# A change to a kernel

A Trainium2 kernel in raw Bass for eight cores. Each change is traced through the code before it is run; then its result is given, and at the end why.

## The inputs

The reference program's inputs, by name, type and shape, before any split over the cores:

~~~text
L0_attn_x: float32 [2, 2048, 256]
L0_attn_wq: float32 [256, 256]
L0_attn_bq: float32 [256]
L0_attn_wu: float32 [256, 256]
L0_attn_bu: float32 [256]
L0_ffn_ln_gamma: float32 [256]
L0_ffn_ln_beta: float32 [256]
L0_ffn_fc1_q: int32 [256, 1024]
L0_ffn_fc1_scales: float32 [2, 1024]
L0_ffn_fc1_bias: float32 [1024]
L0_ffn_fc2_q: int32 [1024, 256]
L0_ffn_fc2_scales: float32 [8, 256]
L0_ffn_fc2_bias: float32 [256]
~~~

## The kernel

This version passes the check below. Parts that the changes do not touch are left out, as marked.

~~~python
from contextlib import ExitStack
import numpy as np
import concourse.bass as bass
import concourse.mybir as mybir
F32 = mybir.dt.float32
F32R = mybir.dt.float32r
I32 = mybir.dt.int32
ALU = mybir.AluOpType
ACT = mybir.ActivationFunctionType
AX = mybir.AxisListType
NCORES = 8
P = 128
EMB = 256
HD = 16
CH = EMB // HD
ROWS = 512
GROUPS = ROWS // P
EH = EMB // P
PLACES = CH // EH
F = 1024
FC = F // P
EPS = 1e-5
SCALE = float(EMB) ** -0.5
BOUND_LIMIT = 60.0
EXACT_INTEGER = 4096.0
LARGEST_EXP = 85.0
RSQRT_GUESS = float(0x5F3759DF + 0x40000000 - 0x00400000)
QT = 512
QS = P * CH // QT
VW = 32
K_ROWS = 4 * HD
COPIES = P // K_ROWS
LATER = GROUPS - 1
WARM = (8, 7, 18)
REST_STEPS = (22, 7)
RING = 6
SCORE_SLOTS = 3
CHUNKS = GROUPS * CH
HALVES = 2 * CHUNKS
NEWTON = 3
FC1_UNITS = [("fc1", f, k) for f in range(FC) for k in range(EH)]
FC2_UNITS = [("fc2", h, f) for h in range(EH) for f in range(FC)]
UNITS = [("keys", 1), ("keys", 2), ("turn_h", 0), ("turn_h", 1), ("turn_q", 0), ("turn_q", 1), ("keys", 3)]\
    + FC1_UNITS[:3] + [("tops",)] + FC1_UNITS[3:] + [("turn_x", 0), ("turn_x", 1)] + FC2_UNITS
EARLIEST = {("keys", 1): 1, ("keys", 2): 3, ("turn_h", 0): 5, ("tops",): 13}
SIDE = len(UNITS)
INDEX = {unit: n for n, unit in enumerate(UNITS)}
PROJECT_FROM = 4
def pe_order():
    steps = [(range(0, 2), False, range(0), False)]
    for t in range(CHUNKS):
        steps.append((range(min(2 * t + 2, HALVES), min(2 * t + 4, HALVES)), True, range(t, t + 1), False))
    return steps
STEPS = pe_order()
def side_order():
    places, unit, projected = {}, 0, 0
    for i, (halves, before, chunks, behind) in enumerate(STEPS):
        for behind_chunks, wanted, weighed in ((False, before, chunks.start), (True, behind, chunks.stop)):
            g, c = divmod(weighed - 1, CH)
            if not wanted or not 0 < weighed < CHUNKS or (c < 1 and g) or c > CH - 2:
                continue
            if projected < g and c >= PROJECT_FROM:
                places[i, behind_chunks] = ("project", projected), weighed - 1, halves.stop - 1
                projected += 1
            elif unit < SIDE and weighed >= EARLIEST.get(UNITS[unit], 0):
                places[i, behind_chunks] = UNITS[unit], weighed - 1, halves.stop - 1
                unit += 1
    assert unit == SIDE and projected == GROUPS - 1
    return places
SIDE_PLACES = side_order()
SIDE_AT = {unit: weighed for unit, weighed, _ in SIDE_PLACES.values() if unit in INDEX}
SCORED_AT = {unit: half for unit, _, half in SIDE_PLACES.values()}
ORDER_OF_SIDES = [unit for unit, _, _ in SIDE_PLACES.values()]
SIDES_BEFORE_PROJECT = [ORDER_OF_SIDES.index(("project", g)) - g for g in range(GROUPS - 1)]
HEAD_OF_SIDE = [SIDE_AT[unit] // CH for unit in UNITS]
WEIGHED_BEFORE = {n: chunks.start for halves, _, chunks, _ in STEPS for n in halves}
for n in range(RING, HALVES):
    assert (n - RING) // 2 < WEIGHED_BEFORE[n]
def build_program():
    nc = bass.Bass("TRN2", target_bir_lowering=False, num_devices=NCORES)
    def dram(name, shape, dt=F32, kind="ExternalInput"):
        return nc.dram_tensor(name, shape, dt, kind=kind).ap()
    n_columns = 5 * EH + FC + FC * EH + EH * FC
    x_rows = dram("x_rows", [P, GROUPS, EMB])
    x_cols = dram("x_cols", [P, GROUPS, EH * P])
# ... lines 86 to 90 left out
    bq_row = dram("bq_row", [1, EMB])
    bq_rows = dram("bq_rows", [P, EMB])
    out_cols = dram("out_cols", [EH, P, ROWS], kind="ExternalOutput")
    with ExitStack() as ctx:
        def sb(name, shape, dt=F32):
            return ctx.enter_context(nc.sbuf_tensor(name, shape, dt))
        def sem(name):
            return ctx.enter_context(nc.semaphore(name))
        with ExitStack() as early:
            w1_again = early.enter_context(nc.sbuf_tensor("w1_again", [P, EH * F], I32))
            w2_again = early.enter_context(nc.sbuf_tensor("w2_again", [P, FC * EMB], I32))
            w_lo = early.enter_context(nc.sbuf_tensor("w_lo", [P, FC * EMB], F32R))
            w1_int = early.enter_context(nc.sbuf_tensor("w1_int", [P, EH * F], I32))
            w2_int = early.enter_context(nc.sbuf_tensor("w2_int", [P, FC * EMB], I32))
            key_rows = early.enter_context(nc.sbuf_tensor("key_rows", [P, CH, 2 * COPIES, 2, HD], F32R))
            query_rows = early.enter_context(nc.sbuf_tensor("query_rows", [P, CH, 2, 2, HD], F32R))
            q0_hi = early.enter_context(nc.sbuf_tensor("q0_hi", [P, CH, HD], F32R))
            q0_lo = early.enter_context(nc.sbuf_tensor("q0_lo", [P, CH, HD], F32R))
# ... lines 109 to 111 left out
        keys = sb("keys", [P, GROUPS, CH, P], F32R)
        queries = sb("queries", [P, GROUPS, PLACES, P], F32R)
        values = sb("values", [P, GROUPS, CH, VW])
        x_in = sb("x_in", [P, GROUPS, EMB])
        xT = sb("xT", [P, GROUPS, EH, P])
# ... lines 117 to 122 left out
        wq_sb = sb("wq_sb", [P, EH, EMB])
# ... lines 124 to 127 left out
        bq_sb = sb("bq_sb", [1, EMB])
        q_hi = sb("q_hi", [P, LATER, EH, P], F32R)
        q_lo = sb("q_lo", [P, LATER, EH, P], F32R)
        q_rows = sb("q_rows", [P, GROUPS, EMB])
# ... lines 132 to 139 left out
        ident = sb("ident", [P, P])
# ... lines 141 to 157 left out
        rden = sb("rden", [P, QT // VW])
        res = sb("res", [P, 2, EH, P])
        acc_T = sb("acc_T", [P, QT])
        attn = sb("attn", [P, EH, P])
        attn_T = sb("attn_T", [P, EH, P])
        minus_ones = attn[:, 0, :]
        minus_w_sum = acc_T[:, 0:EMB]
        minus_w_sum_by_place = attn_T[:, :, :].rearrange("p h n -> p (h n)")
        bq_bc = acc_T[:, EMB:2 * EMB]
        y_tanh = [y_tanh_sb[:, b, :] for b in range(2)]
        y = [y_sb[:, b, :] for b in range(2)]
        s_cols = hT[:, :, :].rearrange("p h n -> p (h n)").rearrange("p (g h n) -> p g h n", h=EH, n=P)
        half_max = q_hi[:, 0, 0, :].bitcast(F32).rearrange("p (t h) -> p t h", h=2)
# ... lines 171 to 177 left out
        def column(n):
            nonlocal at
            at += n
            return cols[:, at - n:at]
# ... lines 182 to 185 left out
        scores_ps = ctx.enter_context(nc.psum_tensor("scores", [P, SCORE_SLOTS * 2 * QT], F32))
        accs_ps = ctx.enter_context(nc.psum_tensor("accs", [P, 2 * QT], F32))
        score_ps = [scores_ps[:, i * 2 * QT:(i + 1) * 2 * QT] for i in range(SCORE_SLOTS)]
        acc_ps = [accs_ps[:, 0:QT], accs_ps[:, QT:2 * QT]]
        bank = [scores_ps[:, i * QT:(i + 1) * QT] for i in range(2 * SCORE_SLOTS)]
        x_loaded = [sem("x_first_loaded"), sem("x_rest_loaded")]
# ... lines 192 to 195 left out
        bq_loaded = sem("bq_loaded")
        bq_rows_loaded = sem("bq_rows_loaded")
        ident_ready = sem("ident_ready")
        ones_ready = sem("ones_ready")
        ones_r_ready = sem("ones_r_ready")
        value_ones_ready = sem("value_ones_ready")
        x0_cols_loaded = sem("x0_cols_loaded")
        x_cols_loaded = sem("x_cols_loaded")
        minus_ones_ready = sem("minus_ones_ready")
        w_sum_in_psum = sem("w_sum_in_psum")
        bq_in_psum = sem("bq_in_psum")
        w_sum_by_place = sem("w_sum_by_place")
        w_sum_saved = sem("w_sum_saved")
        raw_in_psum = sem("raw_in_psum")
        raw_saved = sem("raw_saved")
        first_centred = sem("first_centred")
        centred = sem("centred")
        ln_step = [sem("ln_first_step"), sem("ln_rest_step")]
        xn_ready = sem("xn_ready")
        hn_ready = sem("hn_ready")
        q_rows_ready = sem("q_rows_ready")
        q0_hi_ready = sem("q0_hi_ready")
        q0_lo_ready = sem("q0_lo_ready")
        key_hi_spread = [sem("key_hi_first_spread"), sem("key_hi_rest_spread")]
        key_lo_spread = [sem("key_lo_first_spread"), sem("key_lo_rest_spread")]
# ... lines 221 to 223 left out
        key_bank_turned = sem("key_bank_turned")
        queries0_ready = sem("queries0_ready")
        keys0_ready = sem("keys0_ready")
# ... lines 227 to 277 left out
        def rows_of(g):
            return slice(g * P, (g + 1) * P)
        def side_count(again, unit):
            return SIDE + (FC1_UNITS + FC2_UNITS).index(unit) + 1 if again else INDEX[unit] + 1
        def group_count(again, g):
            return again * GROUPS + g
        def shift_rows(g):
            return (y_hi if g < 2 else y_lo)[0:2, (g % 2) * FC // 2:(g % 2 + 1) * FC // 2, :]\
                .rearrange("r f n -> r (f n)").rearrange("r (c b n) -> r b c n", b=COPIES, n=P)
        STACKS = 2 * COPIES * 4
        def s_place(g, h):
            return acc_ps[g % 2][:, h * P:(h + 1) * P] if g < GROUPS - 1 else bank[h][:, 0:P]
        query_bank = [bank[4], bank[5]]
        key_bank = [bank[2], acc_ps[1], acc_ps[1], acc_ps[1]]
        raw_ps = [bank[0][:, 0:EMB], acc_ps[0][:, 0:EMB], acc_ps[0][:, EMB:2 * EMB], acc_ps[1][:, 0:EMB]]
        w_sum_ps, bq_ps, top0_ps = bank[1][:, 0:EMB], bank[3][:, EMB:2 * EMB], bank[3][:, 0:P]
        FIRST_KEYS, REST_KEYS = slice(0, 4), slice(4, CH)
        def spread_keys(part, which):
            return key_rows[:, which, :, part, :]
        def spread_queries(part, half):
            return query_rows[:, half * CH // 2:(half + 1) * CH // 2, part, :, :]
        def row_part(part, which):
            n = which.stop - which.start
            return (q0_hi, q0_lo)[part][:, which, :].bitcast(F32).unsqueeze(2).to_broadcast([P, n, 2 * COPIES, HD])
        @block.sync
        def _(sp):
            sp.dma_start(x_in[:, 0, :], x_rows[:, 0, :]).then_inc(x_loaded[0], 16)
            sp.dma_start(wq_sb[:, :, :], wq_t).then_inc(wq_loaded, 16)
            sp.dma_start(x_in[:, 1:GROUPS, :], x_rows[:, 1:GROUPS, :]).then_inc(x_loaded[1], 16)
            sp.wait_ge(x_loaded[1], 16)
            sp.dma_start(bq_bc, bq_rows).then_inc(bq_rows_loaded, 16)
            sp.dma_start(cols[:, :], columns).then_inc(cols_loaded, 16)
            sp.dma_start(w1_int[:, :], fc1_q).then_inc(w_loaded[0], 16)
            sp.dma_start(w2_int[:, :], fc2_q).then_inc(w_loaded[1], 16)
            sp.dma_start(wu_sb[:, :, :], wu_t).then_inc(late_loaded, 16)
            def stack(g, part, key_place, query_place):
                flat = part[:, g - 1, :, :].bitcast(F32)
                for copy in range(COPIES):
                    for place in key_place:
                        start = copy * K_ROWS + place * HD
                        sp.dma_start(keys[start:start + HD, g, :, :].bitcast(F32)
                                     .rearrange("d (c h) n -> d c (h n)", h=EH),
                                     flat.rearrange("p h n -> p (h n)")).then_inc(stacked[g], 16)
                    for place in query_place:
                        start = copy * K_ROWS + place * HD
                        sp.dma_start(queries[start:start + HD, g, :, :].bitcast(F32), flat[:, copy, :])\
                            .then_inc(stacked[g], 16)
            for g in range(1, GROUPS):
                sp.wait_ge(q_hi_ready, 1 if g < LATER else 2)
                stack(g, q_hi, (0, 2), (0, 1))
                sp.wait_ge(q_lo_ready, 1 if g < LATER else 2)
                stack(g, q_lo, (1, 3), (2, 3))
            def store(again):
                for g in range(GROUPS):
                    if g < GROUPS - 1:
                        sp.wait_ge(res_ready, again * (GROUPS - 1) + g + 1)
                    else:
                        sp.wait_ge(last_res_ready, EH * (again + 1))
                    sp.dma_start(out_cols[:, :, rows_of(g)].rearrange("h p n -> p h n"), res[:, g % 2, :, :])\
                        .then_inc(stored[g % 2], 16)
            def stack_shift(row, tile):
                for half, shifts in enumerate((y_hi, y_lo)):
                    sp.dma_start(shifts[row:row + 1, :, :].bitcast(F32).rearrange("p f n -> p (f n)"),
                                 tile[half * CHUNKS // 2:(half + 1) * CHUNKS // 2, :].bitcast(F32)).then_inc(shift_stacked, 16)
            store(0)
            sp.wait_ge(wide_ready, 1)
            is_wide = sp.value_load(wide[0:1, 0:1])
            for b in range(2):
                sp.wait_ge(stored[b], 16 * GROUPS // 2)
            with sp.If(is_wide):
                sp.dma_start(w1_again[:, :], fc1_q).then_inc(w_loaded[0], 16)
                sp.dma_start(w2_again[:, :], fc2_q).then_inc(w_loaded[1], 16)
                sp.wait_ge(neg_ready, 2)
                stack_shift(0, neg_hi)
                stack_shift(1, neg_lo)
                store(1)
                for b in range(2):
                    sp.wait_ge(stored[b], 2 * 16 * GROUPS // 2)
        @block.gpsimd
        def _(pool):
# ... lines 358 to 361 left out
            pool.affine_select(out=ident[:, :], in_=ident[:, :], compare_op=ALU.not_equal, fill=1.0,
                               base=0, pattern=[[-1, P]], channel_multiplier=1).then_inc(ident_ready, 1)
            pool.memset(values[:, :, :, HD:VW], 1.0).then_inc(value_ones_ready, 1)
            pool.wait_ge(ones_ready, 1)
            pool.tensor_scalar(ones_r[:, :], ones[0:2, :], 1.0, 0.0, ALU.mult, ALU.add).then_inc(ones_r_ready, 1)
            def square(g):
                pool.wait_ge(values_ready, g + 1)
                pool.tensor_tensor(q_sq[:, g, :].rearrange("p (c d) -> p c d", d=HD), values[:, g, :, 0:HD],
                                   values[:, g, :, 0:HD], ALU.mult).then_inc(q_sq_ready, 1)
            def round_weights(n):
                pool.wait_ge(w_loaded[n], 16)
                pool.tensor_scalar((w1_hi, w2_hi)[n][:, :], (w1_int, w2_int)[n][:, :], -128.0, 1.0,
                                   ALU.add, ALU.mult).then_inc(w_hi_ready, 1)
            pool.wait_ge(q0_hi_ready, 1)
            for half in range(2):
                pool.tensor_scalar(spread_queries(0, half), q0_hi[:, half * CH // 2:(half + 1) * CH // 2, :].bitcast(F32).unsqueeze(2)
                                   .to_broadcast([P, CH // 2, 2, HD]), 1.0, 0.0, ALU.mult, ALU.add).then_inc(query_hi_spread, 1)
            pool.wait_ge(own_diag_ready, 1)
            pool.tensor_scalar(spread_keys(0, REST_KEYS), row_part(0, REST_KEYS), 1.0, 0.0, ALU.mult, ALU.add)\
                .then_inc(key_hi_spread[1], 1)
            round_weights(0)
            for g in range(1, GROUPS):
                pool.wait_ge(q_rows_ready, g)
                pool.tensor_copy(values[:, g, :, 0:HD].rearrange("p (c h) d -> p h c d", h=EH),
                                 q_rows[:, g, :].rearrange("p (h d c) -> p h c d", h=EH, d=HD)).then_inc(values_ready, 1)
                square(g)
            for h in range(EH):
                pool.wait_ge(side_free, side_count(0, ("turn_h", h)))
                pool.tensor_scalar(hT_hi[:, h, :], hT[:, h, :], 1.0, 0.0, ALU.mult, ALU.add).then_inc(hT_hi_ready, 1)
                pool.wait_ge(hT_hi_ready, h + 1)
                pool.tensor_tensor(hT_lo[:, h, :], hT[:, h, :], hT_hi[:, h, :].bitcast(F32), ALU.subtract)\
                    .then_inc(hT_lo_ready, 1)
            round_weights(1)
            def feed_forward(again):
                for f in range(FC):
                    n = again * FC + f
                    pool.wait_ge(y_ready, n + 1)
                    pool.tensor_scalar(y_hi[:, f, :], y[f % 2], 1.0, 0.0, ALU.mult, ALU.add).then_inc(y_hi_ready, 1)
                    pool.wait_ge(y_hi_ready, n + 1)
                    pool.tensor_tensor(y_lo[:, f, :], y[f % 2], y_hi[:, f, :].bitcast(F32), ALU.subtract)\
# ... lines 402 to 410 left out
            def finish(again):
                for g in range(GROUPS - 1):
                    n = group_count(again, g)
                    pool.wait_ge(s_saved, EH * (n + 1))
                    if again * 2 + g >= 2:
                        pool.wait_ge(stored[g % 2], 16 * (again * 2 + g // 2))
                    pool.tensor_tensor(res[:, g % 2, :, :], s_cols[:, g, :, :], gate[:, :, rows_of(g)], ALU.mult)\
                        .then_inc(gated, 1)
                    pool.wait_ge(gated, again * (GROUPS - 1) + g + 1)
                    pool.tensor_tensor(res[:, g % 2, :, :], res[:, g % 2, :, :], xT[:, g, :, :], ALU.add)\
                        .then_inc(res_ready, 1)
            feed_forward(0)
            pool.wait_ge(gate_ready, GROUPS)
            pool.wait_ge(x_cols_loaded, 16)
            pool.wait_ge(late_loaded, 16)
            finish(0)
            pool.wait_ge(wide_ready, 1)
            is_wide = pool.value_load(wide[0:1, 0:1])
            with pool.If(is_wide):
                feed_forward(1)
                pool.wait_ge(gate_ready, 2 * GROUPS)
                finish(1)
        @block.scalar
        def _(act):
            act.dma_start(xT[:, 0, :, :].rearrange("p h n -> p (h n)"), x_cols[:, 0, :]).then_inc(x0_cols_loaded, 16)
            act.dma_start(bq_sb[:, :], bq_row).then_inc(bq_loaded, 16)
            act.dma_start(xT[:, 1:GROUPS, :, :].rearrange("p g h n -> p g (h n)"), x_cols[:, 1:GROUPS, :]).then_inc(x_cols_loaded, 16)
            act.wait_ge(ones_ready, 1)
            act.activation(warm_exp[:, :], ones[:, 0:1], ACT.Exp)
            act.wait_ge(w_sum_in_psum, 1)
            act.activation(minus_w_sum_by_place.rearrange("p (c h d) -> p c h d", h=EH, d=HD),
                           w_sum_ps.rearrange("p (h d c) -> p c h d", h=EH, d=HD), ACT.Copy).then_inc(w_sum_by_place, 1)
            act.activation(minus_w_sum, w_sum_ps, ACT.Copy).then_inc(w_sum_saved, 1)
            act.wait_ge(q0_hi_ready, 1)
            act.activation(spread_keys(0, FIRST_KEYS), row_part(0, FIRST_KEYS), ACT.Copy).then_inc(key_hi_spread[0], 1)
            act.wait_ge(values_ready, 1)
            act.activation(q_sq[:, 0, :].rearrange("p (c d) -> p c d", d=HD), values[:, 0, :, 0:HD], ACT.Square)\
                .then_inc(q_sq_ready, 1)
            act.wait_ge(q0_lo_ready, 1)
            for half in range(2):
                act.activation(spread_queries(1, half), q0_lo[:, half * CH // 2:(half + 1) * CH // 2, :].bitcast(F32).unsqueeze(2)
                               .to_broadcast([P, CH // 2, 2, HD]), ACT.Copy).then_inc(query_lo_spread, 1)
            act.wait_ge(raw_in_psum, 3)
            act.activation(q_rows[:, 1:3, :].rearrange("p g e -> p (g e)"), acc_ps[0], ACT.Copy).then_inc(raw_saved, 1)
            for i in range(2):
                act.wait_ge(query_bank_turned, i + 1)
                act.activation(queries[:, 0, i * 4:(i + 1) * 4, :].rearrange("p c n -> p (c n)"), query_bank[i], ACT.Copy)\
                    .then_inc(queries0_ready, 1)
            def tanh(again, f):
                n = again * FC + f
                act.wait_ge(side_free, side_count(again, ("fc1", f, EH - 1)))
                if n >= 2:
                    act.wait_ge(y_ready, n - 1)
                act.activation(y_tanh[f % 2], y_pre[:, f % 3, :], ACT.Tanh, scale=0.5).then_inc(y_tanh_ready, 1)
            def exp_u(again, h):
                act.wait_ge(clamped_ready, again * EH + h + 1)
                act.activation(gate_den[:, h, :], gate_den[:, h, :], ACT.Exp, scale=-1.0).then_inc(exp_u_ready, 1)
            def exponential(again, n):
                g = n // (2 * CH)
                if not again and n % (2 * CH) == 0:
                    act.wait_ge(shift_ready, min(g, 1) + 1)
                act.wait_ge(scored, again * HALVES + n + 1)
                act.activation(ring[:, n % RING, :], score_ps[n % SCORE_SLOTS], ACT.Exp,
                               bias=0.0 if again else shift[:, g:g + 1], scale=SCALE).then_inc(exped, 1)
            for n in range(HALVES):
                exponential(0, n)
                for f in range(FC):
                    if n == SCORED_AT["fc1", f, 1]:
                        tanh(0, f)
                for h in range(EH):
                    if n == SCORED_AT["fc2", h, FC - 1] + 2:
                        exp_u(0, h)
            act.wait_ge(wide_ready, 1)
            is_wide = act.value_load(wide[0:1, 0:1])
            with act.If(is_wide):
                for f in range(FC):
                    tanh(1, f)
                for h in range(EH):
                    exp_u(1, h)
                for n in range(HALVES):
                    exponential(1, n)
        @block.vector
        def _(dve):
# ... lines 494 to 526 left out
            def centre_first():
                dve.wait_ge(raw_in_psum, 1)
                dve.wait_ge(w_sum_by_place, 1)
                dve.scalar_tensor_tensor(out=q_rows[:, 0, :].rearrange(flat_by_place, h=EH, d=HD),
                                         in0=minus_w_sum_by_place.rearrange(flat_by_place, h=EH, d=HD), scalar=ln_mv[:, 0, 0:1],
                                         in1=raw_ps[0].rearrange(by_place, h=EH, d=HD),
                                         op0=ALU.mult, op1=ALU.add).then_inc(first_centred, 1)
            def centre(g, raw):
                dve.scalar_tensor_tensor(out=q_rows[:, g, :], in0=minus_w_sum, scalar=ln_mv[:, g, 0:1], in1=raw,
                                         op0=ALU.mult, op1=ALU.add).then_inc(centred, 1)
            def scaled(out):
                return dve.scalar_tensor_tensor(out=out.rearrange(rows_by_place, h=EH),
                                                in0=q_rows[:, 0, :].rearrange(flat_by_place, h=EH, d=HD),
                                                scalar=ln_rstd[:, 0:1], in1=bq_ps.rearrange(by_place, h=EH, d=HD),
                                                op0=ALU.mult, op1=ALU.add)
            def first_norm():
                step = ln_step[0]
                dve.wait_ge(x_loaded[0], 16)
                dve.bn_stats(stats[:, 0, :], x_in[:, 0, :]).then_inc(step, 1)
                dve.wait_ge(step, 1)
                dve.bn_aggr(ln_mv[:, 0, :], stats[:, 0, :]).then_inc(step, 1)
                dve.wait_ge(step, 2)
                dve.tensor_scalar(ln_half[:, 0:1], ln_mv[:, 0, 1:2], EPS, -0.5, ALU.add, ALU.mult).then_inc(step, 1)
                for _ in inverse_deviation(step, 3, 0, 1):
                    pass
            def rest_norm():
                step = ln_step[1]
                dve.wait_ge(x_loaded[1], 16)
                for g in range(1, GROUPS):
                    dve.bn_stats(stats[:, g, :], x_in[:, g, :]).then_inc(step, 1)
                    yield
                for g in range(1, GROUPS):
                    dve.wait_ge(step, g)
                    dve.bn_aggr(ln_mv[:, g, :], stats[:, g, :]).then_inc(step, 1)
                    yield
                dve.wait_ge(step, 2 * LATER)
                dve.wait_ge(w_sum_saved, 1)
                dve.wait_ge(raw_in_psum, GROUPS)
                centre(3, raw_ps[3])
                yield
                dve.wait_ge(raw_saved, 1)
                for g in range(1, 3):
                    centre(g, q_rows[:, g, :])
                    yield
                dve.tensor_scalar(ln_half[:, 1:GROUPS], ln_mv[:, 1:GROUPS, 1], EPS, -0.5, ALU.add, ALU.mult).then_inc(step, 1)
                yield
                dve.tensor_scalar(ln_half[:, GROUPS:2 * GROUPS], ln_mv[:, :, 1], -0.5 * (1.0 + EPS), -0.5 * EPS * EPS,
                                  ALU.mult, ALU.add).then_inc(step, 1)
                yield
                yield from inverse_deviation(step, 2 * LATER + 2, 1, 2 * GROUPS)
                dve.wait_ge(step, 2 * LATER + 2 + 2 + 3 * NEWTON)
                dve.wait_ge(bq_rows_loaded, 16)
                for g in range(1, GROUPS):
                    dve.wait_ge(centred, LATER)
                    dve.scalar_tensor_tensor(out=q_rows[:, g, :], in0=q_rows[:, g, :], scalar=ln_rstd[:, g:g + 1], in1=bq_bc,
                                             op0=ALU.mult, op1=ALU.add).then_inc(q_rows_ready, 1)
                    yield
                yield from normalise_rows(hn, GROUPS, hn_ready)
                yield from normalise_rows(xn, 0, xn_ready)
            def normalise_rows(dst, first, done):
                for g in range(GROUPS):
                    dve.tensor_scalar(dst[:, g, :], x_in[:, g, :], ln_mv[:, g, 0:1], ln_rstd[:, first + g:first + g + 1],
                                      ALU.subtract, ALU.mult).then_inc(done, 1)
                    yield
            def lengths(g):
                dve.wait_ge(q_sq_ready, g + 1)
                dve.tensor_reduce(length2[:, g, :], q_sq[:, g, :].rearrange("p (c d) -> p c d", d=HD), AX.X, ALU.add)\
                    .then_inc(length2_ready, 1)
            def own_tops(first, last):
                dve.wait_ge(length2_ready, last)
                dve.tensor_reduce(own_top[:, first:last], length2[:, first:last, :], AX.X, ALU.max).then_inc(own_top_ready, 1)
                dve.wait_ge(own_top_ready, min(first, 1) + 1)
                for g in range(first, last):
                    dve.tensor_scalar(own_diag[:, max(g - 1, 0), :], ident[:, :], own_top[:, g:g + 1], None, ALU.mult)\
                        .then_inc(own_diag_ready, 1)
            def head_shifts(first, last, source):
                dve.tensor_reduce(head_top[:, first:last], source.rearrange("p (g n) -> p g n", n=P), AX.X, ALU.max)\
                    .then_inc(head_top_ready, 1)
                dve.wait_ge(head_top_ready, min(first, 1) + 1)
                dve.tensor_scalar(shift[:, first:last], head_top[:, first:last], -SCALE, None, ALU.mult)\
                    .then_inc(shift_ready, 1)
# ... lines 608 to 617 left out
            dve.tensor_tensor(q0_lo[:, :, :], values[:, 0, :, 0:HD], q0_hi[:, :, :].bitcast(F32), ALU.subtract)\
                .then_inc(q0_lo_ready, 1)
            dve.wait_ge(q0_lo_ready, 1)
            dve.tensor_copy(spread_keys(1, FIRST_KEYS), row_part(1, FIRST_KEYS)).then_inc(key_lo_spread[0], 1)
            lengths(0)
            dve.wait_ge(ident_ready, 2)
            own_tops(0, 1)
            dve.wait_ge(key_bank_turned, 1)
            dve.tensor_copy(keys[:, 0, FIRST_KEYS, :].rearrange("p c n -> p (c n)"), key_bank[0]).then_inc(keys0_ready, 1)
            dve.wait_ge(tops_in_psum, 1)
            head_shifts(0, 1, top0_ps)
            dve.tensor_copy(spread_keys(1, REST_KEYS), row_part(1, REST_KEYS)).then_inc(key_lo_spread[1], 1)
            for _ in range(REST_STEPS[0]):
                next(rest)
            def bank_of(again, unit):
                return acc_ps[1 if again else (HEAD_OF_SIDE[INDEX[unit]] + 1) % 2]
            def save_keys0(i):
                dve.wait_ge(side_in_psum, side_count(0, ("keys", i)))
                dve.tensor_copy(keys[:, 0, i * 4:(i + 1) * 4, :].rearrange("p c n -> p (c n)"), key_bank[i])\
                    .then_inc(keys0_ready, 1)
                dve.wait_ge(keys0_ready, i + 1)
                dve.sem_inc(side_free, 1)
            def split_q(i):
                unit, first, last = ("turn_q", i), (0, 2)[i], (2, 3)[i]
                part = bank_of(0, unit)[:, 0:(last - first) * EMB].rearrange("p (g h n) -> p g h n", h=EH, n=P)
                dve.wait_ge(side_in_psum, side_count(0, unit))
                dve.tensor_copy(q_hi[:, first:last, :, :], part).then_inc(q_hi_ready, 1)
                dve.wait_ge(q_hi_ready, i + 1)
                dve.tensor_tensor(q_lo[:, first:last, :, :], part, q_hi[:, first:last, :, :].bitcast(F32), ALU.subtract)\
                    .then_inc(q_lo_ready, 1)
                dve.wait_ge(q_lo_ready, i + 1)
                dve.sem_inc(side_free, 1)
            def halve_scales():
                dve.wait_ge(cols_loaded, 16)
                dve.tensor_scalar(b2_half[:, :], b2_c, 0.5, None, ALU.mult).then_inc(halves_ready, 1)
                dve.tensor_scalar(s2_quarter[:, :, :].rearrange("p h f -> p (h f)"), s2_c, 0.25, None, ALU.mult)\
                    .then_inc(halves_ready, 1)
            def turn_x(h):
                unit = ("turn_x", h)
                dve.wait_ge(halves_ready, 2)
                dve.wait_ge(side_in_psum, side_count(0, unit))
                dve.tensor_scalar(x_half[:, h, :], bank_of(0, unit), b2_half[:, h:h + 1], None, ALU.add).then_inc(side_free, 1)
            def turn_h(h):
                unit = ("turn_h", h)
                dve.wait_ge(side_in_psum, side_count(0, unit))
                dve.tensor_scalar(hT[:, h, :], bank_of(0, unit), gamma_c[:, h:h + 1], beta_c[:, h:h + 1],
                                  ALU.mult, ALU.add).then_inc(side_free, 1)
# ... lines 665 to 677 left out
            def hidden(again, f):
                m = again * FC + f
                dve.wait_ge(y_tanh_ready, m + 1)
                if m >= 2:
                    dve.wait_ge(y_lo_ready, m - 1)
                dve.scalar_tensor_tensor(out=y[f % 2], in0=y_tanh[f % 2], scalar=1.0, in1=y_pre[:, f % 3, :],
                                         op0=ALU.add, op1=ALU.mult).then_inc(y_ready, 1)
            def add_z(again, h, f):
                unit = ("fc2", h, f)
                dve.wait_ge(side_in_psum, side_count(again, unit))
                if f == 0:
                    dve.wait_ge(side_free, side_count(0, ("turn_x", h)))
                else:
                    dve.wait_ge(side_free, side_count(again, ("fc2", h, f - 1)))
                dve.scalar_tensor_tensor(out=u[:, h, :], in0=bank_of(again, unit), scalar=s2_quarter[:, h, f:f + 1],
                                         in1=(u if f else x_half)[:, h, :], op0=ALU.mult, op1=ALU.add).then_inc(side_free, 1)
            def clamp_u(again, h):
                dve.wait_ge(side_free, side_count(again, ("fc2", h, FC - 1)))
                dve.tensor_scalar(gate_den[:, h, :], u[:, h, :], LARGEST_EXP, -LARGEST_EXP, ALU.min, ALU.max)\
                    .then_inc(clamped_ready, 1)
            def gate_reciprocal(again, h, g):
                dve.wait_ge(gate_den_ready, again * EH + h + 1)
                dve.reciprocal(gate[:, h, rows_of(g)], gate_den[:, h, rows_of(g)]).then_inc(gate_rec_ready, 1)
# ... lines 701 to 764 left out
            def side(unit):
# ... lines 766 to 784 left out
                    hidden(0, which[0] - 1)
                if unit == ("fc2", 0, 1):
                    hidden(0, FC - 1)
                if unit == ("keys", 1):
                    for _ in range(REST_STEPS[1]):
                        next(rest)
                    halve_scales()
                if unit in FC1_UNITS:
                    next(rest, None)
                if unit == ("turn_q", 1):
                    for q in range(1, GROUPS):
                        lengths(q)
                    own_tops(1, GROUPS)
# ... lines 798 to 801 left out
            def side_at(i, behind):
                if (i, behind) in SIDE_PLACES:
                    what = SIDE_PLACES[i, behind][0]
                    if what in INDEX:
                        side(what)
                    else:
                        save_s(0, what[1])
# ... lines 809 to 831 left out
                def rest_of_weights(n):
                    dve.wait_ge(w_loaded[n], 32)
                    dve.scalar_tensor_tensor(out=w_lo[:, :], in0=(w1_again, w2_again)[n][:, :], scalar=-128.0,
                                             in1=(w1_hi, w2_hi)[n][:, :].bitcast(F32), op0=ALU.add, op1=ALU.subtract)\
                        .then_inc(w_lo_ready, 1)
# ... lines 837 to 866 left out
        def _(pe):
            def turn_q(g, place):
                for h in range(EH):
                    mm = pe.transpose(place[:, h * P:(h + 1) * P], q_rows[:, g, h * P:(h + 1) * P], ident[:, :])
                return mm
            def keep_warm(place, times):
                for _ in range(times):
                    pe.matmul(place[:, 0:P], ones[:, :], ones[:, :], start=True, stop=True)
            def turn_queries0(i):
                for c in range(4 * i, 4 * i + 4):
                    mm = pe.transpose(query_bank[i][:, (c % 4) * P:(c % 4 + 1) * P], query_rows[:, 2 * c:2 * c + 2, :, :, :]
                                      .bitcast(F32).rearrange("p c l r d -> p (c l r d)"), ident[:, :])
                mm.then_inc(query_bank_turned, 1)
            def turn_keys0(i):
                for t in range(4 * i, 4 * i + 4):
                    mm = pe.transpose(key_bank[i][:, (t % 4) * P:(t % 4 + 1) * P], key_rows[:, t, :, :, :].bitcast(F32)
                                      .rearrange("p r l d -> p (r l d)"), ident[:, :])
                return mm
            def head_tops(first, last, place):
                mm = pe.matmul(place, ones[:, :], own_diag[:, 0:last - first, :].rearrange("p g n -> p (g n)"),
                               start=True, stop=True)
                return mm
            def raw(g):
                for k in range(EH):
                    mm = pe.matmul(raw_ps[g], xT[:, g, k, :], wq_sb[:, k, :], start=(k == 0), stop=(k == EH - 1))
                mm.then_inc(raw_in_psum, 1)
            pe.wait_ge(ones_ready, 1)
            keep_warm(bank[4], WARM[0])
            pe.wait_ge(minus_ones_ready, 1)
            pe.wait_ge(wq_loaded, 16)
            for k in range(EH):
                mm = pe.matmul(w_sum_ps, minus_ones, wq_sb[:, k, :], start=(k == 0), stop=(k == EH - 1))
            mm.then_inc(w_sum_in_psum, 1)
            pe.wait_ge(x0_cols_loaded, 16)
            raw(0)
            pe.wait_ge(bq_loaded, 16)
            pe.matmul(bq_ps, ones[0:1, :], bq_sb[:, :], start=True, stop=True).then_inc(bq_in_psum, 1)
            pe.wait_ge(x_cols_loaded, 16)
            for g in range(1, GROUPS):
                raw(g)
            pe.wait_ge(ident_ready, 2)
            pe.wait_ge(key_hi_spread[0], 1)
            pe.wait_ge(key_lo_spread[0], 1)
            turn_keys0(0).then_inc(key_bank_turned, 1)
            pe.wait_ge(query_hi_spread, 1)
            pe.wait_ge(query_lo_spread, 1)
            turn_queries0(0)
# ... lines 914 to 918 left out
            def side(again, unit):
# ... lines 920 to 928 left out
                def side_is_free():
                    if done > 1:
                        pe.wait_ge(side_free, done - 1)
# ... lines 932 to 935 left out
                    w1, w2, parts = [w1_hi] * 2, [w2_hi] * 2, [1, 0]
                kind, *which = unit
                if kind == "keys":
                    if which[0] == 1:
                        pe.wait_ge(key_hi_spread[1], 1)
                        pe.wait_ge(key_lo_spread[1], 1)
                        pe.wait_ge(centred, 1)
                    side_is_free()
                    mm = turn_keys0(which[0])
                elif kind == "turn_q":
                    groups = ((1, 2), (3,))[which[0]]
                    pe.wait_ge(q_rows_ready, groups[-1])
                    side_is_free()
# ... lines 949 to 981 left out
            def score(target, t, h, shifted):
                g, c = divmod(t, CH)
                for b in range(COPIES):
                    half = slice(b * K_ROWS, (b + 1) * K_ROWS)
                    mm = pe.matmul(target[:, b * QT:(b + 1) * QT], keys[half, g, c, :],
                                   queries[half, g, 4 * h:4 * h + 4, :].rearrange("p c n -> p (c n)"),
                                   start=True, stop=not shifted)
                if shifted:
                    for b in range(COPIES):
                        mm = pe.matmul(target[:, b * QT:(b + 1) * QT], ones_r[:, :], shift_rows(g)[:, b, 4 * h:4 * h + 4, :],
                                       start=False, stop=True)
                return mm
            def score_half(again, n):
                t, h = divmod(n, 2)
                g, c = divmod(t, CH)
                if not again and g == 0:
                    if c % 4 == 0 and h == 0:
                        pe.wait_ge(keys0_ready, c // 4 + 1)
                    if t == 0:
                        pe.wait_ge(queries0_ready, h + 1)
                    if n == 1:
                        pe.wait_ge(head_top_ready, 1)
                elif not again and c == 0 and h == 0:
                    pe.wait_ge(stacked[g], 16 * STACKS)
                if n >= SCORE_SLOTS:
                    pe.wait_ge(exped, again * HALVES + n - SCORE_SLOTS + 1)
                score(score_ps[n % SCORE_SLOTS], t, h, again).then_inc(scored, 1)
            def weigh(again, t):
                g, c = divmod(t, CH)
                if c == 0:
                    if not again:
                        pe.wait_ge(values_ready, g + 1)
                        if g == 0:
                            pe.wait_ge(value_ones_ready, 1)
                            pe.wait_ge(raw_saved, 1)
                        pe.wait_ge(side_free, len([unit for unit in UNITS if SIDE_AT[unit] < t]))
                    n = group_count(again, g)
                    if n >= 2:
                        pe.wait_ge(s_saved, EH * (n - 1))
                pe.wait_ge(exped, again * HALVES + 2 * t + 2)
                for q in range(QS):
                    mm = pe.matmul(acc_ps[g % 2][q * VW:(q + 1) * VW, :], values[:, g, c, :],
                                   ring[:, (2 * t + q // 2) % RING, q % 2 * QT:(q % 2 + 1) * QT], start=(c == 0), stop=(c == CH - 1),
                                   skip_group_check=True)
                if c == CH - 1:
                    mm.then_inc(pv_done, 1)
            def project(again, g):
                pe.wait_ge(late_loaded, 16)
# ... lines 1030 to 1039 left out
                else:
                    for k in range(EH):
                        pe.wait_ge(attn_T_ready, EH * n + k + 1)
                        for h in range(EH):
                            mm = pe.matmul(s_place(g, h), wu_sb[:, k, h * P:(h + 1) * P], attn_T[:, k, :],
                                           start=(k == 0), stop=(k == EH - 1))
                            if k == EH - 1:
                                mm.then_inc(s_in_psum, 1)
            def side_at(again, i, behind):
                if (i, behind) in SIDE_PLACES:
                    what = SIDE_PLACES[i, behind][0]
                    if what not in INDEX:
                        project(again, what[1])
                    elif not again:
                        side(again, what)
            def attention(again):
                for i, (halves, _, chunks, _) in enumerate(STEPS):
                    for n in halves:
                        score_half(again, n)
                        if n == SCORE_SLOTS - 1 and not again:
                            pe.wait_ge(raw_saved, 1)
                            keep_warm(acc_ps[0], WARM[1])
                    side_at(again, i, False)
                    for t in chunks:
                        weigh(again, t)
                    side_at(again, i, True)
                if not again:
                    pe.wait_ge(side_free, SIDE)
                    pe.wait_ge(s_saved, EH * (GROUPS - 1))
                    pe.wait_ge(excess_ready, 6)
                    pe.transpose(acc_ps[0][0:1, 0:P], excess_top[:, :], ident[:, :]).then_inc(check_in_psum, 1)
                keep_warm(score_ps[2], WARM[2])
                project(again, GROUPS - 1)
# ... lines 1073 to 1098 left out
    def halves(a):
        return np.asarray(a).reshape(-1, P).T
    def by_place(a):
        a = np.asarray(a)
        return a.reshape(a.shape[:-1] + (EH, PLACES, HD)).swapaxes(-1, -2).reshape(a.shape)
# ... lines 1104 to 1117 left out
    for core in range(NCORES):
# ... lines 1119 to 1126 left out
~~~

## The check

Each version is built for the chip and then run in the instruction-level simulator with its race detector on. The run must end, and the outputs must be finite and agree with the reference within bounds. A version can fail by a data race, a semaphore race, a deadlock, NaN or inf, wrong values, a read of memory that it has not written, or a refusal by the build. The simulator fills memory that was never written with NaN and refuses most reads of bytes that still belong to an earlier tile.

## Change 1, to the kernel above

~~~diff
--- before.py
+++ after.py
@@ -31,8 +31,8 @@
 K_ROWS = 4 * HD
 COPIES = P // K_ROWS
 LATER = GROUPS - 1
-WARM = (8, 7, 18)
-REST_STEPS = (22, 7)
+WARM = (6, 5, 18)
+REST_STEPS = (9, 13, 7)
 RING = 6
 SCORE_SLOTS = 3
 CHUNKS = GROUPS * CH
@@ -40,16 +40,18 @@
 NEWTON = 3
 FC1_UNITS = [("fc1", f, k) for f in range(FC) for k in range(EH)]
 FC2_UNITS = [("fc2", h, f) for h in range(EH) for f in range(FC)]
-UNITS = [("keys", 1), ("keys", 2), ("turn_h", 0), ("turn_h", 1), ("turn_q", 0), ("turn_q", 1), ("keys", 3)]\
+UNITS = [("keys", 1), ("keys", 2), ("turn_q", 0), ("turn_h", 0), ("turn_h", 1), ("turn_q", 1), ("keys", 3)]\
     + FC1_UNITS[:3] + [("tops",)] + FC1_UNITS[3:] + [("turn_x", 0), ("turn_x", 1)] + FC2_UNITS
-EARLIEST = {("keys", 1): 1, ("keys", 2): 3, ("turn_h", 0): 5, ("tops",): 13}
+EARLIEST = {("keys", 1): 1, ("keys", 2): 3, ("turn_q", 0): 5, ("tops",): 13}
 SIDE = len(UNITS)
 INDEX = {unit: n for n, unit in enumerate(UNITS)}
 PROJECT_FROM = 4
+RAW_BEHIND = {2: (1, 2), 3: (3,)}
 def pe_order():
-    steps = [(range(0, 2), False, range(0), False)]
-    for t in range(CHUNKS):
-        steps.append((range(min(2 * t + 2, HALVES), min(2 * t + 4, HALVES)), True, range(t, t + 1), False))
+    steps = [(range(0, RING), False, range(0, 1), False)]
+    for t in range(1, CHUNKS):
+        first = max(2 * t + 2, RING)
+        steps.append((range(min(first, HALVES), min(2 * t + 4, HALVES)), True, range(t, t + 1), False))
     return steps
 STEPS = pe_order()
 def side_order():
@@ -161,6 +163,7 @@
         attn = sb("attn", [P, EH, P])
         attn_T = sb("attn_T", [P, EH, P])
         minus_ones = attn[:, 0, :]
+        x0_T = res[:, 0, :, :]
         minus_w_sum = acc_T[:, 0:EMB]
         minus_w_sum_by_place = attn_T[:, :, :].rearrange("p h n -> p (h n)")
         bq_bc = acc_T[:, EMB:2 * EMB]
@@ -199,7 +202,8 @@
         ones_ready = sem("ones_ready")
         ones_r_ready = sem("ones_r_ready")
         value_ones_ready = sem("value_ones_ready")
-        x0_cols_loaded = sem("x0_cols_loaded")
+        x0_turned = sem("x0_turned")
+        x0_T_ready = sem("x0_T_ready")
         x_cols_loaded = sem("x_cols_loaded")
         minus_ones_ready = sem("minus_ones_ready")
         w_sum_in_psum = sem("w_sum_in_psum")
@@ -207,7 +211,6 @@
         w_sum_by_place = sem("w_sum_by_place")
         w_sum_saved = sem("w_sum_saved")
         raw_in_psum = sem("raw_in_psum")
-        raw_saved = sem("raw_saved")
         first_centred = sem("first_centred")
         centred = sem("centred")
         ln_step = [sem("ln_first_step"), sem("ln_rest_step")]
@@ -290,6 +293,7 @@
         query_bank = [bank[4], bank[5]]
         key_bank = [bank[2], acc_ps[1], acc_ps[1], acc_ps[1]]
         raw_ps = [bank[0][:, 0:EMB], acc_ps[0][:, 0:EMB], acc_ps[0][:, EMB:2 * EMB], acc_ps[1][:, 0:EMB]]
+        x0_ps = bank[5][:, 0:EH * P]
         w_sum_ps, bq_ps, top0_ps = bank[1][:, 0:EMB], bank[3][:, EMB:2 * EMB], bank[3][:, 0:P]
         FIRST_KEYS, REST_KEYS = slice(0, 4), slice(4, CH)
         def spread_keys(part, which):
@@ -303,6 +307,7 @@
         def _(sp):
             sp.dma_start(x_in[:, 0, :], x_rows[:, 0, :]).then_inc(x_loaded[0], 16)
             sp.dma_start(wq_sb[:, :, :], wq_t).then_inc(wq_loaded, 16)
+            sp.dma_start(bq_sb[:, :], bq_row).then_inc(bq_loaded, 16)
             sp.dma_start(x_in[:, 1:GROUPS, :], x_rows[:, 1:GROUPS, :]).then_inc(x_loaded[1], 16)
             sp.wait_ge(x_loaded[1], 16)
             sp.dma_start(bq_bc, bq_rows).then_inc(bq_rows_loaded, 16)
@@ -377,8 +382,10 @@
                 pool.tensor_scalar(spread_queries(0, half), q0_hi[:, half * CH // 2:(half + 1) * CH // 2, :].bitcast(F32).unsqueeze(2)
                                    .to_broadcast([P, CH // 2, 2, HD]), 1.0, 0.0, ALU.mult, ALU.add).then_inc(query_hi_spread, 1)
             pool.wait_ge(own_diag_ready, 1)
-            pool.tensor_scalar(spread_keys(0, REST_KEYS), row_part(0, REST_KEYS), 1.0, 0.0, ALU.mult, ALU.add)\
-                .then_inc(key_hi_spread[1], 1)
+            pool.wait_ge(q0_lo_ready, 1)
+            for part, spread in enumerate((key_hi_spread, key_lo_spread)):
+                pool.tensor_scalar(spread_keys(part, REST_KEYS), row_part(part, REST_KEYS), 1.0, 0.0, ALU.mult, ALU.add)\
+                    .then_inc(spread[1], 1)
             round_weights(0)
             for g in range(1, GROUPS):
                 pool.wait_ge(q_rows_ready, g)
@@ -432,11 +439,11 @@
                 finish(1)
         @block.scalar
         def _(act):
-            act.dma_start(xT[:, 0, :, :].rearrange("p h n -> p (h n)"), x_cols[:, 0, :]).then_inc(x0_cols_loaded, 16)
-            act.dma_start(bq_sb[:, :], bq_row).then_inc(bq_loaded, 16)
-            act.dma_start(xT[:, 1:GROUPS, :, :].rearrange("p g h n -> p g (h n)"), x_cols[:, 1:GROUPS, :]).then_inc(x_cols_loaded, 16)
             act.wait_ge(ones_ready, 1)
             act.activation(warm_exp[:, :], ones[:, 0:1], ACT.Exp)
+            act.wait_ge(x0_turned, 1)
+            act.activation(x0_T[:, :, :], x0_ps.rearrange("p (h n) -> p h n", h=EH), ACT.Copy).then_inc(x0_T_ready, 1)
+            act.dma_start(xT[:, :, :, :].rearrange("p g h n -> p g (h n)"), x_cols).then_inc(x_cols_loaded, 16)
             act.wait_ge(w_sum_in_psum, 1)
             act.activation(minus_w_sum_by_place.rearrange("p (c h d) -> p c h d", h=EH, d=HD),
                            w_sum_ps.rearrange("p (h d c) -> p c h d", h=EH, d=HD), ACT.Copy).then_inc(w_sum_by_place, 1)
@@ -450,8 +457,8 @@
             for half in range(2):
                 act.activation(spread_queries(1, half), q0_lo[:, half * CH // 2:(half + 1) * CH // 2, :].bitcast(F32).unsqueeze(2)
                                .to_broadcast([P, CH // 2, 2, HD]), ACT.Copy).then_inc(query_lo_spread, 1)
-            act.wait_ge(raw_in_psum, 3)
-            act.activation(q_rows[:, 1:3, :].rearrange("p g e -> p (g e)"), acc_ps[0], ACT.Copy).then_inc(raw_saved, 1)
+            act.wait_ge(key_bank_turned, 1)
+            act.activation(keys[:, 0, FIRST_KEYS, :].rearrange("p c n -> p (c n)"), key_bank[0], ACT.Copy).then_inc(keys0_ready, 1)
             for i in range(2):
                 act.wait_ge(query_bank_turned, i + 1)
                 act.activation(queries[:, 0, i * 4:(i + 1) * 4, :].rearrange("p c n -> p (c n)"), query_bank[i], ACT.Copy)\
@@ -559,14 +566,11 @@
                     dve.wait_ge(step, g)
                     dve.bn_aggr(ln_mv[:, g, :], stats[:, g, :]).then_inc(step, 1)
                     yield
-                dve.wait_ge(step, 2 * LATER)
                 dve.wait_ge(w_sum_saved, 1)
-                dve.wait_ge(raw_in_psum, GROUPS)
-                centre(3, raw_ps[3])
-                yield
-                dve.wait_ge(raw_saved, 1)
-                for g in range(1, 3):
-                    centre(g, q_rows[:, g, :])
+                for g in range(1, GROUPS):
+                    dve.wait_ge(step, LATER + g)
+                    dve.wait_ge(raw_in_psum, max(g + 1, 3))
+                    centre(g, raw_ps[g])
                     yield
                 dve.tensor_scalar(ln_half[:, 1:GROUPS], ln_mv[:, 1:GROUPS, 1], EPS, -0.5, ALU.add, ALU.mult).then_inc(step, 1)
                 yield
@@ -622,11 +626,8 @@
             lengths(0)
             dve.wait_ge(ident_ready, 2)
             own_tops(0, 1)
-            dve.wait_ge(key_bank_turned, 1)
-            dve.tensor_copy(keys[:, 0, FIRST_KEYS, :].rearrange("p c n -> p (c n)"), key_bank[0]).then_inc(keys0_ready, 1)
             dve.wait_ge(tops_in_psum, 1)
             head_shifts(0, 1, top0_ps)
-            dve.tensor_copy(spread_keys(1, REST_KEYS), row_part(1, REST_KEYS)).then_inc(key_lo_spread[1], 1)
             for _ in range(REST_STEPS[0]):
                 next(rest)
             def bank_of(again, unit):
@@ -788,6 +789,9 @@
                 if unit == ("keys", 1):
                     for _ in range(REST_STEPS[1]):
                         next(rest)
+                if unit == ("keys", 2):
+                    for _ in range(REST_STEPS[2]):
+                        next(rest)
                     halve_scales()
                 if unit in FC1_UNITS:
                     next(rest, None)
@@ -888,23 +892,25 @@
                 return mm
             def raw(g):
                 for k in range(EH):
-                    mm = pe.matmul(raw_ps[g], xT[:, g, k, :], wq_sb[:, k, :], start=(k == 0), stop=(k == EH - 1))
+                    mm = pe.matmul(raw_ps[g], x0_T[:, k, :] if g == 0 else xT[:, g, k, :], wq_sb[:, k, :], start=(k == 0), stop=(k == EH - 1))
                 mm.then_inc(raw_in_psum, 1)
             pe.wait_ge(ones_ready, 1)
             keep_warm(bank[4], WARM[0])
+            pe.wait_ge(ident_ready, 2)
+            pe.wait_ge(x_loaded[0], 16)
+            for h in range(EH):
+                mm = pe.transpose(x0_ps[:, h * P:(h + 1) * P], x_in[:, 0, h * P:(h + 1) * P], ident[:, :])
+            mm.then_inc(x0_turned, 1)
+            keep_warm(bank[4], WARM[1])
             pe.wait_ge(minus_ones_ready, 1)
             pe.wait_ge(wq_loaded, 16)
             for k in range(EH):
                 mm = pe.matmul(w_sum_ps, minus_ones, wq_sb[:, k, :], start=(k == 0), stop=(k == EH - 1))
             mm.then_inc(w_sum_in_psum, 1)
-            pe.wait_ge(x0_cols_loaded, 16)
+            pe.wait_ge(x0_T_ready, 1)
             raw(0)
             pe.wait_ge(bq_loaded, 16)
             pe.matmul(bq_ps, ones[0:1, :], bq_sb[:, :], start=True, stop=True).then_inc(bq_in_psum, 1)
-            pe.wait_ge(x_cols_loaded, 16)
-            for g in range(1, GROUPS):
-                raw(g)
-            pe.wait_ge(ident_ready, 2)
             pe.wait_ge(key_hi_spread[0], 1)
             pe.wait_ge(key_lo_spread[0], 1)
             turn_keys0(0).then_inc(key_bank_turned, 1)
@@ -939,7 +945,7 @@
                     if which[0] == 1:
                         pe.wait_ge(key_hi_spread[1], 1)
                         pe.wait_ge(key_lo_spread[1], 1)
-                        pe.wait_ge(centred, 1)
+                        pe.wait_ge(centred, LATER)
                     side_is_free()
                     mm = turn_keys0(which[0])
                 elif kind == "turn_q":
@@ -1013,7 +1019,7 @@
                         pe.wait_ge(values_ready, g + 1)
                         if g == 0:
                             pe.wait_ge(value_ones_ready, 1)
-                            pe.wait_ge(raw_saved, 1)
+                            pe.wait_ge(centred, 2)
                         pe.wait_ge(side_free, len([unit for unit in UNITS if SIDE_AT[unit] < t]))
                     n = group_count(again, g)
                     if n >= 2:
@@ -1056,9 +1062,10 @@
                 for i, (halves, _, chunks, _) in enumerate(STEPS):
                     for n in halves:
                         score_half(again, n)
-                        if n == SCORE_SLOTS - 1 and not again:
-                            pe.wait_ge(raw_saved, 1)
-                            keep_warm(acc_ps[0], WARM[1])
+                        if n in RAW_BEHIND and not again:
+                            pe.wait_ge(x_cols_loaded, 16)
+                            for later in RAW_BEHIND[n]:
+                                raw(later)
                     side_at(again, i, False)
                     for t in chunks:
                         weigh(again, t)
~~~

### Trace

1. Hunks in order.
- Constants: WARM counts; REST_STEPS becomes three numbers; UNITS moves ("turn_q", 0) ahead of turn_h; EARLIEST follows; RAW_BEHIND is new; pe_order scores six halves in step 0 and weighs chunk 0 there.
- x0_T aliases res[:, 0]; x0_ps is bank[5]; semaphores x0_turned and x0_T_ready replace x0_cols_loaded and raw_saved.
- sync: loads bq_sb. gpsimd: spreads REST_KEYS of both parts. scalar: copies x0_ps, loads all of xT in one DMA, copies keys0 out of bank[2], drops the raw_saved copy.
- vector: centre reads PSUM for groups 1 to 3; the keys0 copy and lo spread go; rest steps are split.
- tensor: x0 transposes, raw(1..3) behind halves 2 and 3, and centred waits.

2. pe_order. Step 0 is halves 0..5, chunk 0. For t=1, first = max(4,6) = 6, so range(6,6) is empty. For t=2, range(6,8); for t=62, range(126,128); for t=63, range(128,128). Every half appears once. The assert gives n=6: 0 < 2, n=7: 0 < 2, n=8: 1 < 3, n=127: 60 < 62. Ring slot 0 is rewritten by exponential(6), which waits `scored` 7. PE issues score 6 after weigh(0), and the TensorE page says matmuls finish in program order, so the slot has been read.

3. side_order. Step 0 has wanted False. Step t offers weighed = t: keys 1 at 1, keys 2 at 3, turn_q 0 at 5, turn_h at 6 and 7, turn_q 1 at 8, keys 3 at 9. halves.stop - 1 stays 2t+3, and is 5 for t=1, so SCORED_AT keeps the old meaning. Are keys in time? Half 8 needs keys0_ready 2 and is scored in step 3, after keys 1 in step 1; half 16 is in step 7, after keys 2; half 24 is in step 11, after keys 3. This closes.

4. x0 path. PE waits ident_ready 2 and x_loaded[0] 16, then transposes `x_in[:, 0, h * P:(h + 1) * P]` into bank[5][:, h*128:(h+1)*128]. ACT waits x0_turned and copies to x0_T, incrementing x0_T_ready; PE waits for it before raw(0). Layout: element [p, h, n] is x[n, h*128+p], the [P, EH, P] form of xT. The packing of x_cols is left out, but wq_t is shared and x_rows is what hn normalises too. The warm matmuls in between write bank[4] while ACT reads bank[5]: different banks. The query transposes into bank[5] come after PE's x0_T_ready wait. Does res clash later? Pool writes res[:, 0] only in finish, after s_saved, which descends from attention on the same PE queue. No unordered pair.

5. Could ACT now hold up w_sum? ACT waits x0_turned first, then w_sum_in_psum. PE issues x0 transposes before w_sum, and minus_ones_ready does not come from this ACT code. xT's DMA is issued after the copy; PE reads groups 1 to 3 only past `pe.wait_ge(x_cols_loaded, 16)`, and Pool's finish waits for it too. bq_sb is now loaded by SP before SP's first wait, with the same bq_loaded. No cycle.

6. keys0 copy. ACT waits key_bank_turned 1, after its query_lo_spread work. PE increments key_bank_turned by turn_keys0(0) before waiting on query_lo_spread, and turn_keys0(0) needs key_hi_spread[0], issued earlier on ACT, and key_lo_spread[0] from DVE. The order is acyclic. Score 1 writes banks 2 and 3: score 0 waited keys0_ready 1, so bank[2] has been read; half 1 waits head_top_ready 1 for bank[3] and queries0_ready 2 for the query banks, before half 2 reuses banks 4 and 5. keys0_ready then counts 1 from ACT and 2.. from DVE; save_keys0(1) needs PE's side, long after keys0_ready 1 was waited for. No mixed increment can satisfy a wait early.

7. raw(1), raw(2) follow half 2 and write acc_ps[0]; raw(3) follows half 3 and writes acc_ps[1][:, 0:256]. DVE's centre(1) waits raw_in_psum max(2,3)=3, so the reader of acc_ps[0] starts only after both writers; centre(2) waits 3; centre(3) waits 4. Is there a collision between centre(1) and raw(3)? acc_ps[0] and acc_ps[1] are separate 512-column banks, so no. weigh(0) writes acc_ps[0] after `pe.wait_ge(centred, 2)`, that is centre 1 and 2. keys 1 writes acc_ps[1] after centred LATER=3. Both closed.

8. Does DVE reach centred 3 without PE passing weigh(0)? REST_STEPS[0] = 9: three bn_stats, three bn_aggr, three centres, and each yield follows its instruction. The ninth next ends after centre(3). It needs raw_in_psum 4, so half 3, so exped 1, so shift_ready 1, which `head_shifts(0, 1, top0_ps)` gives before the nine steps. No loop.

9. centre's data. Step waits are LATER+g = 4, 5, 6, matching bn_aggr of group g; the last leaves step 6 before ln_half reads all of ln_mv. in0 is SBUF and in1 is PSUM: one PSUM input, which the PSUM page permits for VectorE. w_sum_saved guards minus_w_sum. q_rows[:, 1..3] is first written here; the scaling waits centred LATER.

10. Rest steps. Old 22+7 = 29; new 9+13+7 = 29. After nine come two ln_half, then inverse_deviation (left out; its step total 2+3*NEWTON = 11 fits 22), then three q_rows and four hn. So keys 2 ends with q_rows_ready 3 and hn complete. turn_q 0 needs q_rows_ready 2 at place 5, turn_h needs hn at 6: both after keys 2 on DVE, whose work waits on no later side. halve_scales with its cols_loaded wait sits at keys 2, before turn_h reads gamma_c. The xn steps remain for FC1_UNITS.

11. Reordered units. side_count uses INDEX and so follows the new order. split_q(0) ends with a wait on q_lo_ready and then sem_inc; PE's side_is_free holds the next unit until the former ones are freed. Pool produces values and squares before waiting on turn_h, so lengths(q) at turn_q 1 is not stuck. The middles of both side functions are left out.

12. Pool's lo spread. It waits q0_lo_ready, reads q0_lo and writes key_rows part 1, chunks 4 to 15; PE's keys 1 waits key_hi_spread[1] and key_lo_spread[1]. SBUF only, legal for GpSimd. Neither spread reads the other's output, so the GpSimd page's cross-core hazard does not arise.

13. The weighing. No printed line shows a fault. The riskiest access is weigh(0) and keys 1 overwriting the banks that centre reads, closed by `pe.wait_ge(centred, 2)` and `pe.wait_ge(centred, LATER)`, with nine rest steps just reaching them. Residual risk lies in the omitted parts of side. The forecast is a pass.

Verdict before the run: it passes the check (chance of passing: 83 in 100).

### Result

The version passed the check.

## Why change 1 passed

A near version failed with a data race:

~~~text
PsumBankConflict: PSUM bank conflict (core 0): DVE READ(accs) and the earlier PE WRITE(accs) both use PSUM bank 6, partitions 0-31, and nothing orders them: the earlier instruction is PE instruction #41 and engine DVE is only synchronized with PE instructions through #39.
Prior Instruction I-1888 :  PE Matmult out=[dt.float32@accs_set+256:[[1024, 128], [1, 256]]] in=[dt.float32@wq_sb_set+256:[[512, 128], [1, 256]], dt.float32@xT_set+640:[[1024, 128], [1, 128]]] start_tensor_calc=False stop_tensor_calc=True tile_size=(128, 128) tile_position=(0, 0)  update:S[raw_in_psum]++1
[cut]
~~~

From that version to this one:

~~~diff
--- before.py
+++ after.py
@@ -383,6 +383,8 @@
                                    .to_broadcast([P, CH // 2, 2, HD]), 1.0, 0.0, ALU.mult, ALU.add).then_inc(query_hi_spread, 1)
             pool.wait_ge(own_diag_ready, 1)
-            pool.tensor_scalar(spread_keys(0, REST_KEYS), row_part(0, REST_KEYS), 1.0, 0.0, ALU.mult, ALU.add)\
-                .then_inc(key_hi_spread[1], 1)
+            pool.wait_ge(q0_lo_ready, 1)
+            for part, spread in enumerate((key_hi_spread, key_lo_spread)):
+                pool.tensor_scalar(spread_keys(part, REST_KEYS), row_part(part, REST_KEYS), 1.0, 0.0, ALU.mult, ALU.add)\
+                    .then_inc(spread[1], 1)
             round_weights(0)
             for g in range(1, GROUPS):
@@ -568,5 +570,5 @@
                 for g in range(1, GROUPS):
                     dve.wait_ge(step, LATER + g)
-                    dve.wait_ge(raw_in_psum, g + 1)
+                    dve.wait_ge(raw_in_psum, max(g + 1, 3))
                     centre(g, raw_ps[g])
                     yield
@@ -629,5 +631,4 @@
             for _ in range(REST_STEPS[0]):
                 next(rest)
-            dve.tensor_copy(spread_keys(1, REST_KEYS), row_part(1, REST_KEYS)).then_inc(key_lo_spread[1], 1)
             def bank_of(again, unit):
                 return acc_ps[1 if again else (HEAD_OF_SIDE[INDEX[unit]] + 1) % 2]
~~~

The easiest place to break was DVE's read of `raw_ps[1]`. `raw_ps[1]` and `raw_ps[2]` are the two halves of `acc_ps[0]`, one PSUM bank: scores fill banks 0 to 5, so `acc_ps[0]` is bank 6. PE issues `raw(1)` and `raw(2)` back to back behind half 2. `raw_in_psum` reaches 2 after `raw(1)`, 3 after `raw(2)` and 4 after `raw(3)`.

Hunk 2 of the near diff decides it. With `g + 1`, `centre(1)` waits for 2 only, so it may read columns 0 to 255 of bank 6 while `raw(2)` writes columns 256 to 511. The message says so: the earlier writer I-1888 has output `accs_set+256` and `xT_set+640`, which is 2 × 256 + 128, the second matmul of `raw(2)`; it is PE #41, and DVE is synchronized only through #39, likely the end of `raw(1)`. The reader's line is cut; `centre(1)` is likely, since `centre(2)` already waited for 3. `max(g + 1, 3)` gives waits of 3, 3 and 4, so both writers of the bank finish first.

The rule is the skill's PSUM page's and the message's: two engines on one bank and quadrant must be ordered, disjoint columns included. The page says a chip raises a collision error where two such accesses overlap in time; the near version on a chip is not run.

The trace in hindsight. The forecast was right. Step 7 decided it: it put `raw(1)` and `raw(2)` in one bank, recounted the wait as max(2,3)=3, and kept `raw(3)` apart in the other bank. The near run's message is the failure that this wait prevents. Step 13 ranks `weigh(0)` and keys 1 as riskiest, closed by the `centred` waits; those waits do hold. Rechecked: waits 4, 5, 6 in step 9, the nine rest steps of step 8, 9+13+7 = 29 in step 10, side places 1, 3, 5 to 9. Step 4 leaned on the unprinted packing of `x_cols`, step 10 on `inverse_deviation`, step 11 on the middles of both `side` functions; the simulator's pass agrees with those readings.

To carry over. When a reader is moved from an SBUF copy to PSUM directly, make its wait cover every write by another engine that may still be in flight to the same bank and quadrant, not only the write of the columns it reads.
